# A change to a kernel

A Trainium2 kernel in raw Bass. Each change is traced through the code before it is run; then its result is given, and at the end why.

## The kernel

This version passes the check below. Parts that the changes do not touch are left out, as marked.

~~~python
from contextlib import ExitStack
import concourse.bass as bass
from concourse import mybir
F32 = mybir.dt.float32
I32 = mybir.dt.int32
BF16 = mybir.dt.bfloat16
ALU = mybir.AluOpType
ACT = mybir.ActivationFunctionType
AX = mybir.AxisListType
P = 128
NEG = -9.0e15
EPS = 1e-5
# ... lines 13 to 19 left out
def scope(nc, ctx):
    def sb(name, shape, dt=F32):
        return ctx.enter_context(nc.sbuf_tensor(name, shape, dt))
    def ps(name, shape, dt=F32):
        return ctx.enter_context(nc.psum_tensor(name, shape, dt))
    def sem(name):
        return ctx.enter_context(nc.semaphore(name))
# ... lines 27 to 123 left out
    solve(eng, [dict(w, cand=w["round_cand"])], n_seg, HALVINGS[1], EXTRACTIONS[1])
# ... lines 125 to 136 left out
    eng.match_replace(out=w["work"][:, :], in_to_replace=w["hit8"][:, :], in_values=src, imm_value=BIG_E)
# ... lines 138 to 221 left out
def layer0(nc, d, dims, H, ident):
    N, NP, T = dims
    PAIRS = T // 2
    CH = 512
    SEG = (128, 32)
    SEGS = [-(-NP // g) for g in SEG]
    NC = -(-NP // CH)
# ... lines 229 to 233 left out
    with ExitStack() as ctx:
        sb, ps, sem = scope(nc, ctx)
# ... lines 236 to 239 left out
        adj = [sb(f"adj{i}", [P, NP]) for i in range(2)]
# ... lines 241 to 244 left out
        rowmax, negmax, inv_sum, inv_kept = ([w[n] for w in works] for n in ("rowmax", "negmax", "inv_sum", "inv_kept"))
# ... lines 246 to 250 left out
        gate = sb("gate", [P, 1])
# ... lines 252 to 258 left out
        tr = [ps(f"tr{i}", [P, CH]) for i in range(2)]
# ... lines 260 to 263 left out
        loaded = sem("l0_loaded")
        consts, zeroed = sem("l0_consts"), sem("l0_zeroed")
        adj_loaded = [sem(f"l0_adj_loaded{i}") for i in range(2)]
        adj_free = sem("l0_adj_free")
# ... lines 268 to 274 left out
        tr_ready = sem("l0_tr_ready")
# ... lines 276 to 280 left out
        inv_ready = sem("l0_inv_ready")
# ... lines 282 to 292 left out
        def seq(step, p, slot):
            return (p + step * PAIRS) * 2 + slot
        def over_pairs(eng, pair):
            with eng.Fori(0, (PAIRS - 1) // 2) as pp:
                pair(pp * 2, 0, False)
                pair(pp * 2 + 1, 1, False)
            for p in range((PAIRS - 1) // 2 * 2, PAIRS):
                pair(p, p % 2, p + 1 == PAIRS)
        def chunk(step, p, slot, c):
            return step * STEP_CH + PROJ + (p * 2 + slot) * NC + c
        with nc.Block() as block:
# ... lines 304 to 363 left out
                    def pair(p, b, last):
                        add_self(p, 0)
                        add_self(p, 1)
                        if not last:
                            give_q(p + 1, 0)
                            give_q(p + 1, 1)
                        give_rows(p, 0)
                        give_rows(p, 1)
                        give_attended(p, 0)
                        give_attended(p, 1)
# ... lines 374 to 377 left out
            def _(eng):
# ... lines 379 to 384 left out
                for step in range(2):
                    xf = XR[0] if step == 0 else XR[2]
                    xa = XR[0] if step == 0 else XR[1]
                    def project(which, lhsT, rhs, c):
                        n = step * STEP_CH + which * NC + c
                        eng.wait_ge(lg_free, n + 1)
                        eng.matmul(lg[n % 2][0:DA, 0:rhs.shape[1]], lhsT, rhs, start=True, stop=True)\
                           .then_inc(lg_ready, 1)
                    def logits(p, k):
                        eng.wait_ge(qs_ready, seq(step, p, k) + 1)
                        for c in range(NC):
                            n = chunk(step, p, k, c)
                            bank = chunk(step, 0, k, c) % 2
                            sl = cols(c, N)
                            eng.wait_ge(lg_free, n + 1)
                            eng.matmul(lg[bank][:, 0:sl.stop - sl.start], qs[k][:, :], kT[:, sl],
                                       start=True, stop=True).then_inc(lg_ready, 1)
                        eng.drain()
                        eng.sem_inc(qs_free, 1)
                    def rows(p, k):
                        eng.wait_ge(adj_loaded[k], (p + step * PAIRS + 1) * 16)
                        eng.wait_ge(rawR_ready, seq(step, p, k) + 1)
                        for j in range(T):
                            mm = eng.matmul(accR[:, :], adj[k][:, j * P:(j + 1) * P], xf[:, j, :],
# ... lines 409 to 416 left out
                    def attend(p, b, k):
                        t = seq(step, p, k)
                        eng.wait_ge(w_ready, t + 1)
                        def turn(c):
                            sl = cols(c)
                            for j in range(sl.start // P, sl.stop // P):
                                o = j * P - sl.start
                                mm = eng.transpose(tr[(k * NC + c) % 2][:, o:o + P],
                                                   e[b][k][:, j * P:(j + 1) * P], ident[:, :])
                            mm.then_inc(tr_ready, 1)
                        turn(0)
                        for c in range(NC):
# ... lines 429 to 433 left out
                            sl = cols(c)
                            for j in range(sl.start // P, sl.stop // P):
                                o = j * P - sl.start
                                mm = eng.matmul(accA[:, :], wT[(k * NC + c) % 2][:, o:o + P], xa[:, j, 0:P],
# ... lines 438 to 454 left out
                    def pair(p, b, last):
                        rows(p, 0)
                        rows(p, 1)
                        if not last:
                            logits(p + 1, 0)
                            logits(p + 1, 1)
                        rows_transposed(p, 0)
                        rows_transposed(p, 1)
                        for k in range(2):
                            attend(p, b, k)
                            update(p, k)
# ... lines 466 to 478 left out
            def _(eng):
                eng.sem_inc(lg_free, 2)
                for copied in (rawR_ready, xTR_ready, zs_ready, rowA_ready):
                    eng.sem_inc(copied, 1)
                for step in range(2):
                    def project(which, dst, c):
                        n = step * STEP_CH + which * NC + c
                        eng.wait_ge(lg_ready, n + 1)
                        sl = cols(c)
                        eng.activation(dst[:, sl], lg[n % 2][0:DA, 0:sl.stop - sl.start], ACT.Copy)\
                           .then_inc(lg_free, 1)
                    def copy_logits(p, b, k):
                        for c in range(NC):
                            sl = cols(c, N)
                            eng.wait_ge(lg_ready, chunk(step, p, k, c) + 1)
                            eng.activation(e[b][k][:, sl], lg[chunk(step, 0, k, c) % 2][:, 0:sl.stop - sl.start],
                                           ACT.Copy).then_inc(lg_free, 1)
                    def exps(p, b, k):
                        eng.wait_ge(negmax_ready, seq(step, p, k) + 1)
                        eng.activation(e[b][k][:, 0:N], e[b][k][:, 0:N], ACT.Exp, bias=negmax[k][:, :],
                                       accum_out=works[k]["total"][:, :])
# ... lines 500 to 503 left out
                    def copy_rows(p, k):
                        t = seq(step, p, k)
                        eng.wait_ge(accR_ready, t + 1)
                        eng.activation(rawR[k][:, :], accR[:, :], ACT.Copy).then_inc(rawR_ready, 1)
                    def copy_rows_transposed(p, k):
                        t = seq(step, p, k)
                        eng.wait_ge(xtR_ready, t + 1)
                        eng.activation(xTR[k][:, :], xt[:, 0, :], ACT.Copy).then_inc(xTR_ready, 1)
                    def copy_attended(p, k):
                        t = seq(step, p, k)
                        for c in range(NC):
                            sl = cols(c)
                            n = t * NC + c
                            eng.wait_ge(tr_ready, n + 1)
                            eng.wait_ge(wT_free, n + 1)
                            eng.activation(wT[(k * NC + c) % 2][:, 0:sl.stop - sl.start],
                                           tr[(k * NC + c) % 2][:, 0:sl.stop - sl.start],
                                           ACT.Copy).then_inc(wT_ready, 1)
# ... lines 522 to 525 left out
                        eng.activation(xTA[k][:, :], xt[:, 1, :], ACT.Copy).then_inc(xTA_ready, 1)
                        eng.wait_ge(z_ready, t + 1)
                        eng.activation(zs[k][:, :], zp[:, :], ACT.Copy).then_inc(zs_ready, 1)
                    def pair(p, b, last):
# ... lines 530 to 550 left out
            def _(eng):
                flag = eng.alloc_register("open_flag")
# ... lines 553 to 565 left out
                for step in range(2):
                    def tops(p, b, k):
                        eng.wait_ge(lg_free, 2 + chunk(step, p, k, NC - 1) + 1)
# ... lines 569 to 575 left out
                    def select(p, b, k):
                        top_p_select(eng, works[k], e[b][k][:, :], NP, flag, regs)
                        eng.reciprocal(inv_kept[k][:, :], works[k]["kept"][:, :]).then_inc(w_ready, 1)
                    def pair(p, b, last):
                        eng.wait_ge(e_ready, seq(step, p, 1) + 1)
                        start_search(eng, works, SEGS[step], HALVINGS[step], EXTRACTIONS[step])
                        spread_flags(eng, works)
                        select(p, b, 0)
                        for r in range(2):
                            eng.wait_ge(sum_ready, seq(step, p, r) + 1)
                            eng.reciprocal(inv_sum[r][:, :], rawR[r][:, P:P + 1]).then_inc(inv_ready, 1)
                        if not last:
                            tops(p + 1, 1 - b, 0)
                            tops(p + 1, 1 - b, 1)
                        select(p, b, 1)
# ... lines 591 to 593 left out
def layernorm_rows(eng, x, sq, stat, rstd, std_ready, var_ready, turn, T):
# ... lines 595 to 606 left out
    eng.tensor_scalar(stat[:, :], stat[:, :], 1.0 / P, EPS, ALU.mult, ALU.add).then_inc(var_ready, 1)
    eng.wait_ge(std_ready, turn)
# ... lines 609 to 616 left out
def normalize(nc, d, dims, H):
    N, NP, T = dims
    with ExitStack() as ctx:
        sb, ps, sem = scope(nc, ctx)
        X = sb("ln_x", [P, T, P])
# ... lines 622 to 626 left out
        loaded, var_ready, std_ready = sem("ln_loaded"), sem("ln_var_ready"), sem("ln_std_ready")
        with nc.Block() as block:
            @block.sync
            def _(eng):
                eng.dma_start(X[:, :, :], d["x_rows"]).then_inc(loaded, 16)
                eng.dma_start(g[:, :], d["ln_g"].partition_broadcast(P)).then_inc(loaded, 16)
                eng.dma_start(b[:, :], d["ln_b"].partition_broadcast(P)).then_inc(loaded, 16)
            @block.scalar
            def _(eng):
                roots(eng, stat, std_ready, var_ready, 2)
            @block.vector
            def _(eng):
                def over_tiles(v):
                    return v[:, :].unsqueeze(1).to_broadcast([P, T, P])
                layernorm_rows(eng, H, sq, stat, rstd, std_ready, var_ready, 1, T)
                eng.wait_ge(loaded, 48)
                eng.tensor_tensor(H[:, :, :], H[:, :, :], over_tiles(g), ALU.mult)
                eng.drain()
                eng.tensor_tensor(H[:, :, :], H[:, :, :], over_tiles(b), ALU.add)
                eng.drain()
                eng.tensor_tensor(H[:, :, :], H[:, :, :], X[:, :, :], ALU.add)
                eng.drain()
                layernorm_rows(eng, H, sq, stat, rstd, std_ready, var_ready, 2, T)
def graph_sums(nc, d, dims, H, ident, diag, epm, negs):
    N, NP, T = dims
    HEADS = 3
    BUFS = 4
    with ExitStack() as ctx:
        sb, ps, sem = scope(nc, ctx)
# ... lines 656 to 658 left out
        adj = [sb(f"g_adj{i}", [P, NP]) for i in range(BUFS)]
        pos = [sb(f"pos{i}", [P, NP], BF16) for i in range(2)]
        neg = [sb(f"neg{i}", [P, NP], BF16) for i in range(2)]
        dblock = [sb(f"dblock{i}", [P, P]) for i in range(2)]
        dsum = [sb(f"dsum{i}", [P, 1]) for i in range(2)]
        WT = sb("gat_WT_s", [P, HEADS, P])
        av = sb("gat_a_s", [P, HEADS, 2])
        V = sb("V", [P, 3, HEADS])
# ... lines 667 to 678 left out
        loaded = sem("g_loaded")
        adj_loaded = [sem(f"g_adj_loaded{i}") for i in range(BUFS)]
        adj_free = sem("g_adj_free")
# ... lines 682 to 689 left out
        NC = -(-T // 4)
# ... lines 691 to 696 left out
        with nc.Block() as block:
            @block.sync
            def _(eng):
                eng.dma_start(WT[:, :, :], d["gat_WT"]).then_inc(loaded, 16)
                eng.dma_start(av[:, :, :], d["gat_a"]).then_inc(loaded, 16)
                def load(r, q):
                    t = r * BUFS + q
                    eng.wait_ge(adj_free, t + 1)
                    eng.dma_start(adj[q][:, :], d["adjT"][bass.ds(t * P, P), :]).then_inc(adj_loaded[q], 16)
                over_tiles(eng, load)
                eng.wait_ge(sums_copied, T + 2)
                eng.dma_start(d["nsT"], nsT[:, :]).then_inc(stored, 16)
                eng.wait_ge(stored, 16)
            @block.tensor
            def _(eng):
                eng.sem_inc(adj_free, BUFS)
                eng.sem_inc(mask_free, 2)
                for c in range(NC):
                    if c >= 2:
                        eng.wait_ge(hT_ready, c - 1)
                    for j in range(4 * c, min(4 * c + 4, T)):
                        mm = eng.transpose(tp[c % 2][:, (j % 4) * P:(j % 4 + 1) * P], H[:, j, :], ident[:, :])
                    mm.then_inc(hT_turned, 1)
                eng.wait_ge(loaded, 32)
                for h in range(HEADS):
                    mm = eng.matmul(vp[:, h, :], WT[:, h, :], av[:, h, :], start=True, stop=True)
                mm.then_inc(v_summed, 1)
                eng.wait_ge(hT_ready, NC)
                eng.wait_ge(v_ready, 1)
                for j in range(T):
                    mm = eng.matmul(yp[:, j, :], hT[:, j * P:(j + 1) * P], V[:, :, :].rearrange("p a b -> p (a b)"),
                                    start=True, stop=True)
                mm.then_inc(y_summed, 1)
                eng.wait_ge(y_ready, 1)
                eng.wait_ge(ones_ready, 1)
                def tile(r, q):
# ... lines 733 to 735 left out
                    for j in range(T):
                        mm = eng.matmul(sp[k], H[:, j, :], adj[q][:, j * P:(j + 1) * P],
                                        start=(j == 0), stop=(j == T - 1))
                    mm.then_inc(adj_free, 1)
                    for j in range(T):
                        sl = slice(j * P, (j + 1) * P)
# ... lines 742 to 751 left out
            def _(eng):
                eng.sem_inc(sums_copied, 2)
                for c in range(NC):
                    n = min(512, NP - c * 512)
                    eng.wait_ge(hT_turned, c + 1)
                    eng.activation(hT[:, c * 512:c * 512 + n], tp[c % 2][:, 0:n], ACT.Copy).then_inc(hT_ready, 1)
# ... lines 758 to 767 left out
            def _(eng):
                eng.memset(ones[:, :], 1.0).then_inc(ones_ready, 1)
                eng.wait_ge(v_summed, 1)
                for part in range(3):
                    mm = eng.tensor_copy(V[:, part, :], vp[:, :, part % 2])
                mm.then_inc(v_ready, 1)
# ... lines 774 to 782 left out
                eng.tensor_tensor(y0[:, :, :], y1[:, :, :], Y[:, :, 1, :], ALU.subtract)
                eng.drain()
                eng.tensor_copy(Y[:, :, 2, :], y0[:, :, :]).then_inc(y_ready, 1)
                def masks(r, q):
                    t, k = r * BUFS + q, q % 2
                    eng.wait_ge(adj_loaded[q], (r + 1) * 16)
                    block_ = adj[q][:, bass.ds(t * P, P)]
                    eng.tensor_tensor(dblock[k][:, :], block_, ident[:, :], ALU.mult)
                    eng.drain()
                    eng.tensor_tensor(block_, block_, dblock[k][:, :], ALU.subtract)
                    eng.tensor_reduce(dsum[k][:, :], dblock[k][:, :], AX.X, ALU.add)
                    eng.drain()
                    eng.tensor_copy(diag[:, bass.ds(t, 1)], dsum[k][:, :])
                    eng.wait_ge(mask_free, t + 1)
                    eng.tensor_scalar(pos[k][:, :], adj[q][:, :], 0.0, None, ALU.is_gt)
                    eng.tensor_scalar(neg[k][:, :], adj[q][:, :], 0.0, None, ALU.is_lt)
                    eng.drain()
                    eng.sem_inc(mask_ready, 1)
                over_tiles(eng, masks)
                eng.wait_ge(sums_copied, T + 2)
                eng.tensor_tensor(esum[:, :, :], raw[:, :, 0:6], raw[:, :, 6:12], ALU.add)
                eng.drain()
# ... lines 805 to 822 stand in the diff
        W = sb("gat_W_s", [P, HEADS, P])
        dblock = sb("a_dblock", [P, P])
# ... lines 825 to 850 stand in the diff
        acc_ready = sem("a_acc_ready")
        rows_ready = sem("a_rows_ready")
        rt_ready = sem("a_rt_ready")
# ... lines 854 to 1012 stand in the diff
                regs = [eng.alloc_register(f"neg_group{q}") for q in range(4)]
                eng.memset(w["flags"][:, :], 0.0)
                eng.drain()
# ... lines 1016 to 1071 stand in the diff
        ones = sb("ones_all", [P, P])
        O = sb("O", [P, T, P])
        sq = sb("o_sq", [P, T, P])
        stat = sb("o_stat", [P, T])
        rstd = sb("o_rstd", [P, T])
        h = [sb(f"h_pair{b}", [P, 2, P]) for b in range(2)]
        sT = [[sb(f"sT{g}{b}", [P, 2, P]) for b in range(2)] for g in range(2)]
# ... lines 1079 to 1083 left out
        tp = ps("o_tp", [P, 2, P])
        gp = ps("o_gp", [P, G, 4 * P])
        loaded, ones_ready = sem("o_loaded"), sem("o_ones_ready")
# ... lines 1087 to 1095 left out
        def in_pairs(make, eng):
            with eng.Fori(0, PAIRS // 2) as pp:
                make(pp * 2, 0)
                make(pp * 2 + 1, 1)
            if PAIRS % 2:
                make(PAIRS - 1, (PAIRS - 1) % 2)
        with nc.Block() as block:
            @block.sync
            def _(eng):
                for g, name in enumerate(("edge", "node")):
                    eng.dma_start(Wi[g][:, :], d[f"{name}_WihT"]).then_inc(loaded, 16)
                    eng.dma_start(Wh[g][:, :], d[f"{name}_WhhT"]).then_inc(loaded, 16)
                eng.wait_ge(ones_ready, 1)
                for g, name in enumerate(("edge", "node")):
                    eng.dma_start(bias[g][0:1, 0:3 * P], d[f"{name}_bih"]).then_inc(loaded, 16)
# ... lines 1111 to 1116 stand in the diff
                   .then_inc(stored, 16)
                if N % P:
                    eng.dma_start(d["out"][whole * P:N, :], H[0:N % P, whole, :]).then_inc(stored, 16)
                eng.wait_ge(stored, 32 if N % P else 16)
# ... lines 1121 to 1127 stand in the diff
                    eng.tensor_copy(sT[0][b][:, :, :].rearrange("p a b -> p (a b)"), nsT[:, bass.ds(p * 2 * P, 2 * P)])
                    eng.tensor_copy(sT[1][b][:, :, :].rearrange("p a b -> p (a b)"), gsT[:, bass.ds(p * 2 * P, 2 * P)])
                    eng.drain()
                    eng.sem_inc(tiles_ready, 1)
# ... lines 1132 to 1138 stand in the diff
                    for k in range(2):
                        mm = eng.transpose(tp[:, k, :], h[b][:, k, :], ident[:, :])
                    mm.then_inc(tp_ready, 1)
                    RZ, NN = slice(0, 2 * P), slice(2 * P, 3 * P)
                    eng.wait_ge(hT_ready, p + 1)
                    for k in range(2):
                        eng.wait_ge(gates_used, p * 2 + k + 1)
                        for g in range(2):
                            out = gp[:, k * 2 + g, :]
                            rzp, inp, hnp = out[:, 0:2 * P], out[:, 2 * P:3 * P], out[:, 3 * P:4 * P]
                            eng.matmul(rzp, ones[:, :], bias[g][:, 0:2 * P], start=True, stop=False)
                            eng.matmul(rzp, sT[g][b][:, k, :], Wi[g][:, RZ], start=False, stop=False)
                            eng.matmul(rzp, hTt[:, k, :], Wh[g][:, RZ], start=False, stop=True)
                            eng.matmul(inp, ones[:, :], bias[g][:, 2 * P:3 * P], start=True, stop=False)
                            eng.matmul(inp, sT[g][b][:, k, :], Wi[g][:, NN], start=False, stop=True)
                            eng.matmul(hnp, ones[:, :], bias[g][:, 3 * P:4 * P], start=True, stop=False)
                            mm = eng.matmul(hnp, hTt[:, k, :], Wh[g][:, NN], start=False, stop=True)
                        mm.then_inc(gates_summed, 1)
                in_pairs(sums, eng)
            @block.scalar
            def _(eng):
                def gates(p, b):
                    eng.wait_ge(tp_ready, p + 1)
                    eng.activation(hTt[:, :, :], tp[:, :, :], ACT.Copy).then_inc(hT_ready, 1)
                    eng.wait_ge(mixed, p + 1)
                    for k in range(2):
                        G2 = slice(k * 2, k * 2 + 2)
                        eng.wait_ge(gates_summed, p * 2 + k + 1)
                        eng.activation(rz[:, G2, :], gp[:, G2, 0:2 * P], ACT.Sigmoid).then_inc(rz_ready, 1)
                        eng.wait_ge(arg_ready, p * 2 + k + 1)
                        eng.activation(new[:, G2, :], arg[:, G2, :], ACT.Sigmoid, scale=2.0).then_inc(new_ready, 1)
                in_pairs(gates, eng)
                roots(eng, stat, std_ready, var_ready, 1)
            @block.vector
            def _(eng):
# ... lines 1174 to 1180 left out
                def states(p, b):
# ... lines 1182 to 1200 left out
                    eng.tensor_tensor(O[:, bass.ds(p * 2, 2), :], mix[:, 0:G:2, :], mix[:, 1:G:2, :], ALU.add)
# ... lines 1202 to 1205 left out
                eng.tensor_tensor(O[:, :, :], O[:, :, :], diag[:, :].unsqueeze(2).to_broadcast([P, T, P]), ALU.mult)
                eng.drain()
                eng.tensor_tensor(H[:, :, :], H[:, :, :], O[:, :, :], ALU.add)
                eng.drain()
                layernorm_rows(eng, H, sq, stat, rstd, std_ready, var_ready, 1, T)
                eng.sem_inc(normed, 1)
def program(nc, d, dims):
    N, NP, T = dims
    with ExitStack() as ctx:
        sb, ps, sem = scope(nc, ctx)
        H = sb("H", [P, T, P])
        ident = sb("ident", [P, P])
        layer0(nc, d, dims, H, ident)
        normalize(nc, d, dims, H)
        diag = sb("diag", [P, T])
# ... lines 1221 to 1229 stand in the diff
    import numpy as np
    import concourse.bacc as bacc
    from concourse.bass_utils import run_bass_kernel_spmd
    c = np.ascontiguousarray
    N, D = x.shape
    T = -(-N // P)
    T += T % 2
    NP = T * P
    rows = np.concatenate([x] + [x[-1:]] * (NP - N), axis=0)
    adj_rows = np.zeros((NP, NP), adj.dtype)
    adj_rows[:N, :N] = adj
    arrays = {
        "x_rows": rows,
        "x_t": c(rows.T),
        "adj": adj_rows,
        "adjT": c(adj_rows.reshape(T, P, T, P).transpose(0, 3, 2, 1)).reshape(NP, NP),
# ... lines 1246 to 1251 left out
        "edge_bih": L1_gnn_edge_bih.reshape(1, -1), "edge_bhh": L1_gnn_edge_bhh.reshape(1, -1),
        "node_WihT": c(L1_gnn_node_Wih.T), "node_WhhT": c(L1_gnn_node_Whh.T),
        "node_bih": L1_gnn_node_bih.reshape(1, -1), "node_bhh": L1_gnn_node_bhh.reshape(1, -1),
    }
    arrays = {f"in_{name}": c(a) for name, a in arrays.items()}
    nc = bacc.Bacc("TRN2", target_bir_lowering=False, num_devices=1)
# ... lines 1258 to 1263 stand in the diff
    return r.results[0]["out_rows"]
~~~

## The check

Each version is built for the chip and then run in the instruction-level simulator with its race detector on. The run must end, and the outputs must be finite and agree with the reference within bounds. A version can fail by a data race, a semaphore race, a deadlock, NaN or inf, wrong values, a read of memory that it has not written, or a refusal by the build. The simulator fills memory that was never written with NaN and refuses most reads of bytes that still belong to an earlier tile.

## Change 1, to the kernel above

~~~diff
--- before.py
+++ after.py
@@ -805,18 +805,21 @@
                 eng.tensor_tensor(esum[:, :, :], esum[:, :, :], raw[:, :, 12:18], ALU.add)
                 eng.drain()
                 eng.scalar_tensor_tensor(epm[:, :, :], esum[:, :, :], 0.2, esum[:, :, :], ALU.mult, ALU.max)
-def attention(nc, d, dims, H, ident, epm, negs, gsT):
+def attention(nc, d, dims, H, ident, epm, negs):
     N, NP, T = dims
     HEADS = 3
     PAIRS = T // 2
     NC = -(-NP // 512)
-    HALF = NP // 2
+    PER_PAIR = 2 * HEADS * NC
+    BANKS = 6
     RING = 3
+    LEAD = BANKS - 1
+    order = [(k, h) for k in range(2) for h in range(HEADS)]
     with ExitStack() as ctx:
         sb, ps, sem = scope(nc, ctx)
         EB = sb("EB", [P, 2 * HEADS, NP])
         adj = [sb(f"a_adj{i}", [P, NP]) for i in range(2)]
-        off = sb("off", [P, NP])
+        adjT = sb("a_adjT", [P, NP])
         negmask = sb("negmask", [P, NP], mybir.dt.uint8)
         prob = [sb(f"prob{i}", [P, NP]) for i in range(HEADS)]
         pT = [sb(f"pT{i}", [P, 512]) for i in range(RING)]
@@ -825,26 +828,25 @@
         mx = [sb(f"a_mx{i}", [P, 1]) for i in range(HEADS)]
         gate = sb("a_gate", [P, 1])
         negmax = [sb(f"a_negmax{i}", [P, 1]) for i in range(HEADS)]
-        den = [sb(f"a_den{i}", [P, 2]) for i in range(HEADS)]
+        den = [sb(f"a_den{i}", [P, 1]) for i in range(HEADS)]
         inv = [sb(f"a_inv{i}", [P, 1]) for i in range(HEADS)]
         rows = sb("a_rows", [P, P])
         rowsT = sb("a_rowsT", [P, HEADS, P])
+        gs = [sb(f"a_gs{i}", [P, P]) for i in range(2)]
         w = {"flags": sb("a_flags", [P, 32]), "flags_t": sb("a_flags_t", [P, 32]),
              "flag_max": sb("a_flag_max", [P, 1]), "flag_int": sb("a_flag_int", [P, 1], I32)}
-        tr = [ps(f"a_tr{i}", [P, 512]) for i in range(RING)]
+        tr = [ps(f"a_tr{i}", [P, 512]) for i in range(BANKS)]
         acc = ps("a_acc", [P, P])
-        rt = ps("a_rt", [P, P])
-        sup = ps("a_sup", [P, P])
+        rs = ps("a_rs", [P, 2, P])
+        rt, sup = rs[:, 0, :], rs[:, 1, :]
         loaded = sem("a_loaded")
         adj_loaded = [sem(f"a_adj_loaded{i}") for i in range(2)]
-        adj_free = sem("a_adj_free")
-        prob_free = sem("a_prob_free")
-        eb_turned, eb_ready = sem("a_eb_turned"), sem("a_eb_ready")
-        diag_out = sem("a_diag_out")
+        adjT_loaded = [sem(f"a_adjT_loaded{c}") for c in range(NC)]
+        eb_turned = sem("a_eb_turned")
+        eb_copied = [sem(f"a_eb_copied{i}") for i in range(2)]
         logit_ready = sem("a_logit_ready")
         exp_ready = sem("a_exp_ready")
         inv_ready = sem("a_inv_ready")
-        weight_ready = sem("a_weight_ready")
         tr_ready = sem("a_tr_ready")
         pT_ready = sem("a_pT_ready")
         pT_free = sem("a_pT_free")
@@ -854,159 +856,167 @@
         rowsT_ready = sem("a_rowsT_ready")
         sup_ready = sem("a_sup_ready")
         sup_copied = sem("a_sup_copied")
-        def seq(p, k, h):
-            return (p * 2 + k) * HEADS + h
-        def ring(k, h, c):
-            return ((k * HEADS + h) * NC + c) % RING
+        gs_stored = sem("a_gs_stored")
+        EB_GROUPS = 2 * HEADS * NC
+        def width(c):
+            return min(512, NP - c * 512)
+        def blocks(c):
+            return range(4 * c, min(4 * c + 4, T))
+        def seq(p, n):
+            return p * 2 * HEADS + n
+        def chunk(p, g):
+            return p * PER_PAIR + g
+        def over_pairs(eng, pair):
+            pair(0, True, False)
+            with eng.Fori(1, PAIRS - 1) as p:
+                pair(p, False, False)
+            pair(PAIRS - 1, False, True)
         with nc.Block() as block:
             @block.sync
             def _(eng):
+                eng.dma_start(adj[0][:, :], d["adj"][0:P, :]).then_inc(adj_loaded[0], 16)
                 eng.dma_start(W[:, :, :], d["gat_W"]).then_inc(loaded, 16)
+                eng.dma_start(adj[1][:, :], d["adj"][P:2 * P, :]).then_inc(adj_loaded[1], 16)
+                for c in range(NC):
+                    sl = slice(c * 512, c * 512 + width(c))
+                    eng.dma_start(adjT[:, sl], d["adjT"][0:P, sl]).then_inc(adjT_loaded[c], 16)
+                def after(p, k, more_rows, more_turned):
+                    if more_rows:
+                        eng.wait_ge(logit_ready, seq(p, k * HEADS + HEADS - 1) + 1)
+                        eng.dma_start(adj[k][:, :], d["adj"][bass.ds((p * 2 + k + 2) * P, P), :])\
+                           .then_inc(adj_loaded[k], 16)
+                    if more_turned:
+                        for c in range(NC):
+                            sl = slice(c * 512, c * 512 + width(c))
+                            eng.wait_ge(pT_ready, chunk(p, (k * HEADS + HEADS - 1) * NC + c) + 1)
+                            eng.dma_start(adjT[:, sl], d["adjT"][bass.ds((p * 2 + k + 1) * P, P), sl])\
+                               .then_inc(adjT_loaded[c], 16)
+                with eng.Fori(0, PAIRS - 1) as p:
+                    after(p, 0, True, True)
+                    after(p, 1, True, True)
+                after(PAIRS - 1, 0, False, True)
+            @block.gpsimd
+            def _(eng):
                 with eng.Fori(0, PAIRS) as p:
                     for k in range(2):
-                        eng.wait_ge(adj_free, p * 2 + k + 1)
-                        eng.dma_start(adj[k][:, :], d["adj"][bass.ds((p * 2 + k) * P, P), :])\
-                           .then_inc(adj_loaded[k], 16)
+                        t = p * 2 + k
+                        eng.wait_ge(sup_copied, t + 1)
+                        eng.dma_start(d["gsT"][:, bass.ds(t * P, P)], gs[k][:, :]).then_inc(gs_stored, 16)
+                eng.wait_ge(gs_stored, 16 * T)
             @block.tensor
             def _(eng):
-                eng.sem_inc(prob_free, 3)
-                eng.sem_inc(pT_free, RING)
-                eng.sem_inc(sup_ready, 1)
-                for g in range(2 * HEADS * NC):
+                for g in range(EB_GROUPS):
                     h, c = g // NC, g % NC
                     if g >= 2:
-                        eng.wait_ge(eb_ready, g - 1)
-                    for j in range(4 * c, min(4 * c + 4, T)):
+                        eng.wait_ge(eb_copied[g % 2], g // 2)
+                    for j in blocks(c):
                         mm = eng.transpose(tr[g % 2][:, (j % 4) * P:(j % 4 + 1) * P],
                                            epm[:, j, h:h + 1].to_broadcast([P, P]), ident[:, :])
                     mm.then_inc(eb_turned, 1)
-                eng.wait_ge(eb_ready, 2 * HEADS * NC)
+                for i in range(2):
+                    eng.wait_ge(eb_copied[i], EB_GROUPS // 2)
                 eng.wait_ge(loaded, 16)
-                def finish(p, k, h):
-                    q = seq(p, k, h)
-                    eng.wait_ge(rows_ready, q + 2)
-                    eng.wait_ge(rowsT_ready, q + 1)
-                    eng.transpose(rt[:, :], rows[:, :], ident[:, :]).then_inc(rt_ready, 1)
+                def turn(p, g, first, last_read):
+                    if g >= PER_PAIR:
+                        p, g = p + 1, g - PER_PAIR
+                    n, c = g // NC, g % NC
+                    if c == 0:
+                        eng.wait_ge(exp_ready, seq(p, n) + 1)
+                    if not (first and g < BANKS):
+                        eng.wait_ge(pT_ready, chunk(p, g) - BANKS + 1)
+                    for j in blocks(c):
+                        mm = eng.transpose(tr[g % BANKS][:, (j % 4) * P:(j % 4 + 1) * P],
+                                           prob[order[n][1]][:, j * P:(j + 1) * P], ident[:, :])
+                        if last_read and j == 4 * c and len(blocks(c)) > 1:
+                            mm.then_inc(pT_free, 1)
+                    mm.then_inc(tr_ready, 1)
+                def turn_rows(p, n):
+                    q = seq(p, n)
+                    eng.wait_ge(rows_ready, q + 1)
+                    if order[n][1] == 0:
+                        eng.wait_ge(sup_copied, p * 2 + order[n][0])
+                    eng.wait_ge(rowsT_ready, q)
+                    eng.transpose(rt, rows[:, :], ident[:, :]).then_inc(rt_ready, 1)
+                def project(p, n):
+                    k, h = order[n]
                     if h == HEADS - 1:
-                        eng.wait_ge(rowsT_ready, q + 2)
-                        eng.wait_ge(sup_copied, p * 2 + k + 1)
+                        t = p * 2 + k
+                        eng.wait_ge(rowsT_ready, seq(p, n) + 1)
+                        eng.wait_ge(sup_copied, t)
                         for g in range(HEADS):
-                            mm = eng.matmul(sup[:, :], W[:, g, :], rowsT[:, g, :],
+                            mm = eng.matmul(sup, W[:, g, :], rowsT[:, g, :],
                                             start=(g == 0), stop=(g == HEADS - 1))
                         mm.then_inc(sup_ready, 1)
-                def head(p, k, h, before):
-                    q = seq(p, k, h)
-                    eng.wait_ge(weight_ready, q + 1)
-                    def turn(c):
-                        for j in range(4 * c, min(4 * c + 4, T)):
-                            mm = eng.transpose(tr[ring(k, h, c)][:, (j % 4) * P:(j % 4 + 1) * P],
-                                               prob[h][:, j * P:(j + 1) * P], ident[:, :])
-                        mm.then_inc(tr_ready, 1)
-                    for c in range(RING - 1):
-                        turn(c)
-                    for c in range(NC):
-                        if c + RING - 1 < NC:
-                            turn(c + RING - 1)
-                        if c == 3 and before is not None:
-                            finish(*before)
-                        eng.wait_ge(pT_ready, q * NC + c + 1)
-                        if c == 0:
-                            eng.wait_ge(rows_ready, q + 1)
-                        for j in range(4 * c, min(4 * c + 4, T)):
-                            mm = eng.matmul(acc[:, :], pT[ring(k, h, c)][:, (j % 4) * P:(j % 4 + 1) * P],
+                def pair(p, first, last):
+                    for g in range(PER_PAIR):
+                        n, c = g // NC, g % NC
+                        if g + LEAD < PER_PAIR or not last:
+                            turn(p, g + LEAD, first and g + LEAD < PER_PAIR, c == 0 and not (first and g == 0))
+                        before = None if first and n == 0 else (p, n - 1) if n else (p - 1, len(order) - 1)
+                        if before is not None and c == 3:
+                            turn_rows(*before)
+                        if before is not None and c == NC - 1:
+                            project(*before)
+                        eng.wait_ge(pT_ready, chunk(p, g) + 1)
+                        if c == 0 and before is not None:
+                            eng.wait_ge(rows_ready, seq(p, n))
+                        for j in blocks(c):
+                            mm = eng.matmul(acc[:, :], pT[g % RING][:, (j % 4) * P:(j % 4 + 1) * P],
                                             H[:, j, :], start=(j == 0), stop=(j == T - 1))
-                            if c + RING == NC and j == 4 * c:
-                                mm.then_inc(prob_free, 1)
-                        if c == NC - 1:
-                            mm.then_inc(acc_ready, 1)
-                            eng.drain()
-                            eng.sem_inc(pT_free, 1)
-                        else:
-                            mm.then_inc(pT_free, 1)
-                def pair(p, before):
-                    for k in range(2):
-                        for h in range(HEADS):
-                            head(p, k, h, before)
-                            before = (p, k, h)
-                pair(0, None)
-                with eng.Fori(1, PAIRS) as p:
-                    pair(p, (p - 1, 1, HEADS - 1))
-                finish(PAIRS - 1, 1, HEADS - 1)
+                        mm.then_inc(acc_ready if c == NC - 1 else pT_free, 1)
+                for g in range(LEAD):
+                    turn(0, g, True, False)
+                over_pairs(eng, pair)
+                turn_rows(PAIRS - 1, len(order) - 1)
+                project(PAIRS - 1, len(order) - 1)
             @block.scalar
             def _(eng):
-                for copied in (rows_ready, rowsT_ready, sup_copied):
-                    eng.sem_inc(copied, 1)
-                for g in range(2 * HEADS * NC):
+                for g in range(0, EB_GROUPS, 2):
                     h, c = g // NC, g % NC
-                    n = min(512, NP - c * 512)
                     eng.wait_ge(eb_turned, g + 1)
-                    eng.activation(EB[:, h, c * 512:c * 512 + n], tr[g % 2][:, 0:n], ACT.Copy)\
-                       .then_inc(eb_ready, 1)
-                def exp(p, k, h, part):
-                    sl = slice(0, HALF) if part == 0 else slice(HALF, NP)
-                    if part == 0:
-                        eng.wait_ge(logit_ready, seq(p, k, h) + 1)
-                    eng.activation(prob[h][:, sl], prob[h][:, sl], ACT.Exp, bias=negmax[h][:, :],
-                                   accum_out=den[h][:, part:part + 1])
-                    if part == 1:
-                        eng.drain()
-                        eng.sem_inc(exp_ready, 1)
-                def finish(p, k, h):
-                    q = seq(p, k, h)
+                    eng.activation(EB[:, h, c * 512:c * 512 + width(c)], tr[g % 2][:, 0:width(c)], ACT.Copy)\
+                       .then_inc(eb_copied[0], 1)
+                def exp(p, n):
+                    if n >= len(order):
+                        p, n = p + 1, n - len(order)
+                    h = order[n][1]
+                    eng.wait_ge(logit_ready, seq(p, n) + 1)
+                    eng.activation(prob[h][:, :], prob[h][:, :], ACT.Exp, bias=negmax[h][:, :],
+                                   accum_out=den[h][:, :])
+                    eng.drain()
+                    eng.sem_inc(exp_ready, 1)
+                def copy_rows(p, n):
+                    eng.wait_ge(acc_ready, seq(p, n) + 1)
+                    eng.wait_ge(inv_ready, seq(p, n) + 1)
+                    eng.activation(rows[:, :], acc[:, :], ACT.Copy, scale=inv[order[n][1]][:, :])\
+                       .then_inc(rows_ready, 1)
+                def copy_turned(p, n):
+                    k, h = order[n]
                     t = p * 2 + k
-                    eng.wait_ge(rt_ready, q + 1)
+                    eng.wait_ge(rt_ready, seq(p, n) + 1)
                     if h == 0:
+                        eng.wait_ge(sup_ready, t)
+                    eng.activation(rowsT[:, h, :], rt, ACT.Copy).then_inc(rowsT_ready, 1)
+                    if h == HEADS - 1:
                         eng.wait_ge(sup_ready, t + 1)
-                    eng.activation(rowsT[:, h, :], rt[:, :], ACT.Copy).then_inc(rowsT_ready, 1)
-                    if h == HEADS - 1:
-                        eng.wait_ge(sup_ready, t + 2)
-                        eng.activation(gsT[:, bass.ds(t * P, P)], sup[:, :], ACT.Copy, scale=1.0 / HEADS)
+                        eng.wait_ge(gs_stored, 16 * t - 16 * k)
+                        eng.activation(gs[k][:, :], sup, ACT.Copy, scale=1.0 / HEADS)
                         eng.drain()
                         eng.sem_inc(sup_copied, 1)
-                def copies(p, k, h, before, ahead):
-                    q = seq(p, k, h)
-                    for c in range(NC):
-                        n = min(512, NP - c * 512)
-                        eng.wait_ge(tr_ready, q * NC + c + 1)
-                        eng.wait_ge(pT_free, q * NC + c + 1)
-                        eng.activation(pT[ring(k, h, c)][:, 0:n], tr[ring(k, h, c)][:, 0:n], ACT.Copy)\
-                           .then_inc(pT_ready, 1)
-                        if c == 4 and before is not None:
-                            finish(*before)
-                        if c in (1, 3) and ahead is not None:
-                            exp(*ahead, c // 2)
-                    eng.wait_ge(acc_ready, q + 1)
-                    eng.wait_ge(inv_ready, q + 1)
-                    eng.activation(rows[:, :], acc[:, :], ACT.Copy, scale=inv[h][:, :]).then_inc(rows_ready, 1)
-                order = [(k, h) for k in range(2) for h in range(HEADS)]
-                AHEAD = 2
-                def pair(p, before, last):
-                    for n, (k, h) in enumerate(order):
-                        if n + AHEAD < len(order):
-                            ahead = (p, *order[n + AHEAD])
-                        else:
-                            ahead = None if last else (p + 1, *order[n + AHEAD - len(order)])
-                        copies(p, k, h, before, ahead)
-                        before = (p, k, h)
-                for n in range(AHEAD):
-                    exp(0, *order[n], 0)
-                    exp(0, *order[n], 1)
-                pair(0, None, False)
-                with eng.Fori(1, PAIRS - 1) as p:
-                    pair(p, (p - 1, 1, HEADS - 1), False)
-                pair(PAIRS - 1, (PAIRS - 2, 1, HEADS - 1), True)
-                finish(PAIRS - 1, 1, HEADS - 1)
-            @block.gpsimd
-            def _(eng):
-                eng.sem_inc(adj_free, 2)
-                with eng.Fori(0, PAIRS) as p:
-                    for k in range(2):
-                        for h in range(HEADS):
-                            eng.wait_ge(exp_ready, seq(p, k, h) + 1)
-                            eng.tensor_tensor(prob[h][:, :], prob[h][:, :], adj[k][:, :], ALU.mult)
-                            eng.drain()
-                            eng.sem_inc(weight_ready, 1)
-                        eng.sem_inc(adj_free, 1)
+                def pair(p, first, last):
+                    for n in range(len(order)):
+                        before = None if first and n == 0 else (p, n - 1) if n else (p - 1, len(order) - 1)
+                        if before is not None:
+                            copy_rows(*before)
+                        if n + 2 < len(order) or not last:
+                            exp(p, n + 2)
+                        if before is not None:
+                            copy_turned(*before)
+                exp(0, 0)
+                exp(0, 1)
+                over_pairs(eng, pair)
+                copy_rows(PAIRS - 1, len(order) - 1)
+                copy_turned(PAIRS - 1, len(order) - 1)
             @block.vector
             def _(eng):
                 flag = eng.alloc_register("negative_flag")
@@ -1016,56 +1026,80 @@
                 eng.tensor_reduce(w["flags"][:, 0:1], negs[:, :], AX.X, ALU.max)
                 spread_flags(eng, [w])
                 load_flag(eng, w, flag, regs)
-                eng.wait_ge(eb_ready, 2 * HEADS * NC)
-                def without_diagonal(p, k):
+                for g in range(1, EB_GROUPS, 2):
+                    h, c = g // NC, g % NC
+                    eng.wait_ge(eb_turned, g + 1)
+                    eng.tensor_copy(EB[:, h, c * 512:c * 512 + width(c)], tr[g % 2][:, 0:width(c)])\
+                       .then_inc(eb_copied[1], 1)
+                eng.drain()
+                eng.wait_ge(eb_copied[0], EB_GROUPS // 2)
+                def masks(p, k):
                     eng.wait_ge(adj_loaded[k], (p + 1) * 16)
+                    eng.memset(gate[:, :], 0.0)
                     block_ = adj[k][:, bass.ds((p * 2 + k) * P, P)]
-                    eng.tensor_tensor(dblock[:, :], block_, ident[:, :], ALU.mult)
-                    eng.drain()
-                    eng.tensor_tensor(block_, block_, dblock[:, :], ALU.subtract)
-                    eng.drain()
-                    eng.tensor_scalar(off[:, :], adj[k][:, :], 0.0, NEG, ALU.is_le, ALU.mult)
-                    eng.drain()
-                def logits(p, k, h):
-                    eng.wait_ge(prob_free, seq(p, k, h) + 1)
+                    with eng.If(eng.snap(flag) > 0):
+                        eng.tensor_tensor(dblock[:, :], block_, ident[:, :], ALU.mult)
+                        eng.drain()
+                        eng.tensor_tensor(block_, block_, dblock[:, :], ALU.subtract)
+                        eng.drain()
+                        eng.tensor_scalar(negmask[:, :], adj[k][:, :], 0.0, None, ALU.is_lt)
+                        eng.drain()
+                    eng.tensor_scalar(adj[k][:, :], adj[k][:, :], 0.0, NEG, ALU.is_le, ALU.mult)
+                    eng.drain()
+                    eng.scalar_tensor_tensor(block_, ident[:, :], NEG, block_, ALU.mult, ALU.min)
+                    eng.drain()
+                def logits(p, n, early):
+                    if n >= len(order):
+                        p, n = p + 1, n - len(order)
+                    k, h = order[n]
+                    if h == 0:
+                        masks(p, k)
+                    if not early:
+                        eng.wait_ge(tr_ready, (seq(p, n) - 2) * NC)
                     eng.memset(gate[:, :], 0.0)
-                    eng.tensor_tensor_reduce(prob[h][:, :], off[:, :], EB[:, h, :], 1.0, -3.0e38,
+                    eng.tensor_tensor_reduce(prob[h][:, :], adj[k][:, :], EB[:, h, :], 1.0, -3.0e38,
                                              ALU.add, ALU.max, mx[h][:, :])
                     eng.drain()
                     with eng.If(eng.snap(flag) > 0):
-                        eng.tensor_scalar(negmask[:, :], adj[k][:, :], 0.0, None, ALU.is_lt)
-                        eng.drain()
                         eng.copy_predicated(prob[h][:, :], negmask[:, :], EB[:, HEADS + h, :])
                         eng.drain()
                         eng.tensor_reduce(mx[h][:, :], prob[h][:, :], AX.X, ALU.max)
                         eng.drain()
                     eng.tensor_scalar(negmax[h][:, :], mx[h][:, :], -1.0, None, ALU.mult)\
                        .then_inc(logit_ready, 1)
-                def inverse(p, k, h):
-                    eng.wait_ge(exp_ready, seq(p, k, h) + 1)
-                    eng.tensor_reduce(inv[h][:, :], den[h][:, :], AX.X, ALU.add)
-                    eng.drain()
-                    eng.reciprocal(inv[h][:, :], inv[h][:, :]).then_inc(inv_ready, 1)
-                def pair(p, before):
-                    for k in range(2):
-                        for h in range(HEADS):
-                            if h == 0:
-                                without_diagonal(p, k)
-                            logits(p, k, h)
-                            if before is not None:
-                                inverse(*before)
-                            before = (p, k, h)
-                pair(0, None)
-                with eng.Fori(1, PAIRS) as p:
-                    pair(p, (p - 1, 1, HEADS - 1))
-                inverse(PAIRS - 1, 1, HEADS - 1)
-def gates_and_output(nc, d, dims, H, ident, diag, gsT):
+                def weigh(p, n, first):
+                    k, h = order[n]
+                    for c in range(NC):
+                        g = n * NC + c
+                        eng.wait_ge(tr_ready, chunk(p, g) + 1)
+                        if h == 0:
+                            eng.wait_ge(adjT_loaded[c], (p * 2 + k + 1) * 16)
+                        if not (first and g < RING):
+                            eng.wait_ge(pT_free, chunk(p, g) - RING + 1)
+                        eng.tensor_tensor(pT[g % RING][:, 0:width(c)], tr[g % BANKS][:, 0:width(c)],
+                                          adjT[:, c * 512:c * 512 + width(c)], ALU.mult).then_inc(pT_ready, 1)
+                def inverse(p, n):
+                    eng.wait_ge(exp_ready, seq(p, n) + 1)
+                    if not (isinstance(p, int) and p == 0 and n < HEADS):
+                        eng.wait_ge(rows_ready, seq(p, n) - HEADS + 1)
+                    eng.reciprocal(inv[order[n][1]][:, :], den[order[n][1]][:, :]).then_inc(inv_ready, 1)
+                def pair(p, first, last):
+                    for n in range(len(order)):
+                        if n + 2 < len(order) or not last:
+                            logits(p, n + 2, first and n == 0)
+                        inverse(p, n)
+                        weigh(p, n, first)
+                logits(0, 0, True)
+                logits(0, 1, True)
+                over_pairs(eng, pair)
+def gates_and_output(nc, d, dims, H, ident, diag):
     N, NP, T = dims
     PAIRS = T // 2
     G = 4
     with ExitStack() as ctx:
         sb, ps, sem = scope(nc, ctx)
         nsT = sb("o_nsT", [P, NP])
+        gsT = sb("o_gsT", [P, NP])
         Wi = [sb(f"Wi{g}", [P, 3 * P]) for g in range(2)]
         Wh = [sb(f"Wh{g}", [P, 3 * P]) for g in range(2)]
         bias = [sb(f"bias{g}", [P, 4 * P]) for g in range(2)]
@@ -1111,6 +1145,7 @@
                     eng.dma_start(bias[g][1:2, 0:2 * P], d[f"{name}_bhh"][:, 0:2 * P]).then_inc(loaded, 16)
                     eng.dma_start(bias[g][1:2, 3 * P:4 * P], d[f"{name}_bhh"][:, 2 * P:3 * P]).then_inc(loaded, 16)
                 eng.dma_start(nsT[:, :], d["nsT"]).then_inc(loaded, 16)
+                eng.dma_start(gsT[:, :], d["gsT"]).then_inc(loaded, 16)
                 eng.wait_ge(normed, 1)
                 whole = N // P
                 eng.dma_start(d["out"][0:whole * P, :].rearrange("(t p) d -> p t d", p=P), H[:, 0:whole, :])\
@@ -1121,7 +1156,7 @@
             @block.gpsimd
             def _(eng):
                 eng.sem_inc(tiles_free, 2)
-                eng.wait_ge(loaded, 16 * 11)
+                eng.wait_ge(loaded, 16 * 12)
                 def give(p, b):
                     eng.wait_ge(tiles_free, p + 1)
                     eng.tensor_copy(h[b][:, :, :], H[:, bass.ds(p * 2, 2), :])
@@ -1132,7 +1167,7 @@
                 in_pairs(give, eng)
             @block.tensor
             def _(eng):
-                eng.wait_ge(loaded, 16 * 11)
+                eng.wait_ge(loaded, 16 * 12)
                 eng.wait_ge(ones_ready, 1)
                 def sums(p, b):
                     eng.wait_ge(tiles_ready, p + 1)
@@ -1221,9 +1256,8 @@
         epm = sb("epm", [P, T, 6])
         negs = sb("negs", [P, T])
         graph_sums(nc, d, dims, H, ident, diag, epm, negs)
-        gsT = sb("gsT", [P, NP])
-        attention(nc, d, dims, H, ident, epm, negs, gsT)
-        gates_and_output(nc, d, dims, H, ident, diag, gsT)
+        attention(nc, d, dims, H, ident, epm, negs)
+        gates_and_output(nc, d, dims, H, ident, diag)
 def kernel(x, adj, L0_gnn_W1, L0_gnn_W2, L0_gnn_W3, L0_gnn_U1, L0_gnn_U2, L0_gnn_ln_g, L0_gnn_ln_b,
            L1_gnn_gat_W, L1_gnn_gat_a, L1_gnn_edge_Wih, L1_gnn_edge_Whh, L1_gnn_edge_bih, L1_gnn_edge_bhh,
            L1_gnn_node_Wih, L1_gnn_node_Whh, L1_gnn_node_bih, L1_gnn_node_bhh):
@@ -1258,6 +1292,7 @@
     d = {name[3:]: nc.dram_tensor(name, a.shape, F32, kind="ExternalInput").ap() for name, a in arrays.items()}
     d["x_rows"] = d["x_rows"].rearrange("(t p) d -> p t d", p=P)
     d["nsT"] = nc.dram_tensor("nsT_scratch", (P, NP), F32, kind="Internal").ap()
+    d["gsT"] = nc.dram_tensor("gsT_scratch", (P, NP), F32, kind="Internal").ap()
     d["out"] = nc.dram_tensor("out_rows", (N, D), F32, kind="ExternalOutput").ap()
     program(nc, d, (N, NP, T))
     r = run_bass_kernel_spmd(nc, [arrays], core_ids=[0])
~~~

### Trace

1. The hunks, in order.
 - `attention` signature and constants: drops `gsT` and `HALF`; adds `PER_PAIR`, `BANKS = 6`, `LEAD = 5`, `order`.
 - Buffers: `off` gone; `adjT`, `gs[0..1]` new; `den` is one column; `tr` grows to 6 PSUM tensors; `rt` and `sup` become halves of `rs`.
 - Semaphores: `adj_free`, `prob_free`, `weight_ready`, `eb_ready`, `diag_out` gone; `adjT_loaded[c]`, `eb_copied[0..1]`, `gs_stored` new.
 - Sync: loads `adj[k]` and, by chunk, `adjT`. Gpsimd: stores `gs[k]` to DRAM and no longer multiplies.
 - Tensor: transposes run five chunks ahead; `pT_free` is partly raised by a transpose.
 - Scalar: even EB copies, whole-row exp, row copies, `gs`. Vector: odd EB copies, in-place masks, `weigh`.
 - `gates_and_output`: own `gsT`, loaded from DRAM, count 12. `program`/`kernel`: scratch `gsT`.

2. Space. PSUM: 6 `tr` of 2 KiB, `acc`, `rs`: eight banks if each takes one. `rs` is 1 KiB, so it fits one bank. SBUF: `off` and the global `gsT` go, `adjT` and 1 KiB of `gs` come, so it falls by nearly one row buffer. In the last phase `gsT` merely moves.

3. EB phase. N is not printed; NC = 6, T = 22 serves as trial (36 groups). PE group 2 waits `eb_copied[0] >= 1`, group 3 `eb_copied[1] >= 1`, group 35 `eb_copied[1] >= 17`; each count means all earlier groups in that bank were copied. Before the main transposes both must be 18. Vector drains its own copies and waits `eb_copied[0]` before logits. Each semaphore has one incrementer, so no mixing.

4. Chunk ring on PE. Iteration G issues transpose G+5 into bank (G+5)%6 = (G-1)%6, waiting `pT_ready >= G`; weigh 0..G-1 have then finished. The first five plus G=0's chunk 5 fill six untouched banks. First trip of the loop: p=1, g=0, G=36 waits for 36. PER_PAIR is a multiple of 6 and 3, so `g % BANKS` and `g % RING` agree across pairs. Last pair: g=30 turns 35; from 31 on none.

5. Does `pT_free` lose counts where `acc_ready` takes the increment? Chunk 5's last matmul raises `acc_ready`; at G=6 `turn(…, last_read=True)` has its first transpose raise `pT_free`. The Trainium skill's TensorE page says MATMULs start and complete in program order, and a transpose is a MATMUL, so this implies chunk 5's reads ended. T is even, so a chunk has 2 or 4 blocks and the first transpose differs from the one raising `tr_ready`. Weigh 8 waits `pT_free >= 6`, i.e. chunks 0..5. At g=0 of p=1 the increment covers chunk 35 of the previous pair. At the last pair g=30, 35 < 36, so the turn exists. The turn there needs only `pT_ready >= G`, which the preceding iteration already waited for. No cycle.

6. With NC = 5 instead, the last head's `c == 0` turn would be absent (25+5 = 30). Weigh 27 wants 25 counts, and chunk 25's own increment supplies the 25th. Completion in program order still means chunk 24 ended. No stop there either, though a count is lost.

7. `prob` and logits. Logits m waits `tr_ready >= (m-2)*NC`: heads 0..m-3 fully transposed, the last readers of `prob[m%3]`. At vector step n, m = n+2 asks n*NC, which weigh(n-1) already met. The three early calls use heads 0, 1, 2, untouched buffers. `negmax` and `den` from head m-3: the transposes follow `exp_ready`, and inverse(m-3) precedes on the same queue, with drains between.

8. Cycle across engines. Vector n: logits(n+2), inverse(n), weigh(n). Scalar n: rows(n-1), exp(n+2), turned(n-1). PE in head n at c=1 needs exp(n+1), done in scalar step n-1 before `copy_turned(n-2)`. PE head n at c=0 waits `rows_ready >= n`, given by scalar step n after `copy_turned(n-2)`, whose `rt` came in head n-1 at c=3. For h=2, `copy_turned(2)` needs `sup_ready`, raised in head 3 at c=5; head 4's exp was done in step 2 and head 5's in step 3 before that wait. Inverse(n) asks `rows_ready >= n-2`. All of these point backward.

9. `rt` and `sup` in one bank. The Trainium skill's PSUM page makes a PE write beside an ACT read in one bank and quadrant a collision. Transpose h=0 waits `sup_copied >= t`; transposes h=1,2 wait `rowsT_ready >= q`; `project` waits `rowsT_ready >= seq+1`. ACT reads `sup` after `sup_ready >= t+1`, and the next `rt` write waits `sup_copied`. Only one accumulation group is open there, so bit clearing is harmless. `rowsT[:, 0]` is rewritten after `sup_ready >= t`. `rows` is rewritten after `rt_ready`, and `acc` after `rows_ready`.

10. `adj`. `masks` turns it into the penalty in place. The reload waits `logit_ready` for head 2 of the tile, past a drain. Load counts 16(p+1) with one DMA in flight. Sync order at pair p: adj[0], adjT, adj[1], adjT. Vector n=4 needs adj[0]'s reload, issued once head 2's logits exist (step 0), before sync blocks on `pT_ready`. Next pair's n=1 needs adj[1], issued after head 2's weigh and logits 5. Final: p = PAIRS-2, k=1 loads row tile T-1, in bounds.

11. `adjT`. Chunk c reloads after `pT_ready` of head (k,2) chunk c, the last reader; weigh at h=0 waits (2p+k+1)*16 on that chunk's own semaphore. Layout: `transpose(0, 3, 2, 1)` puts column-within-block on partitions and row last, matching the transposed `prob` block. The multiply has one PSUM and one SBUF input on Vector, which is legal.

12. Does the unremoved diagonal in `adjT` change values? `scalar_tensor_tensor(block_, ident, NEG, block_, mult, min)` gives NEG on the diagonal, and off it min(-0, penalty) keeps the penalty. exp of about -9e15 is 0, so the product is 0. A row with no off-diagonal positive or negative entry would get probability near 1/NP on the diagonal, times adj's self entry, where the old code gave 0. Padded rows have zero adj. Whether a real isolated row exists rests on unprinted inputs; the effect would be small per row.

13. Negative branch: `negmask` is made after diagonal removal and before the in-place overwrite, and used by all three heads before the next `masks`. `gate` memsets are separated by drains.

14. `gs_stored`. Both k wait 32p; k=0 passes it before DMA 2p is issued, so partial counts of a later DMA cannot fill it. Gpsimd ends on 16T, which is complete. `gates_and_output` loads 4+6+1+1 = 12, matching `16 * 12`. The DRAM read sits in a later Block, as `nsT`'s does, after the final wait.

15. Waits of zero appear (`rowsT_ready >= 0`, `gs_stored >= 0`, `sup_ready >= 0`). They hold at once if the builder takes them; the Trainium skill does not say.

16. Weighing: no certain fault. The riskiest new access is vector's rewrite of `pT` after a head's last chunk, closed by the first transpose's `then_inc(pT_free, 1)` and PE's program-order completion. Residual doubt: isolated rows, and the detector's view of that ordering. The forecast is a pass.

Verdict before the run: it passes the check (chance of passing: 82 in 100).

### Result

The version passed the check.

## Why change 1 passed

A near version failed with a data race:

~~~text
PsumBankConflict: PSUM bank conflict (core 0): PE WRITE(a_acc) and the earlier Activation READ(a_acc) both use PSUM bank 6, partitions 0-31, and nothing orders them: the earlier instruction is Activation instruction #1246 and engine PE is only synchronized with Activation instructions through #1244.
Prior Instruction I-19020 : ACT Activation wait:S[a_inv_ready]>=1 out=[dt.float32@a_rows_set:[[128, 128], [1, 128]]] in=[dt.float32@a_acc_set:[[256, 128], [1, 128]], 0, dt.float32@a_inv0_set:[[1, 128], [1, 1]], 0] func=ActivationFunctionType.Copy  update:S[a_rows_ready]++1
[cut]
~~~

From that version to this one:

~~~diff
--- before.py
+++ after.py
@@ -837,5 +837,5 @@
              "flag_max": sb("a_flag_max", [P, 1]), "flag_int": sb("a_flag_int", [P, 1], I32)}
         tr = [ps(f"a_tr{i}", [P, 512]) for i in range(BANKS)]
-        acc = ps("a_acc", [P, 2, P])
+        acc = ps("a_acc", [P, P])
         rs = ps("a_rs", [P, 2, P])
         rt, sup = rs[:, 0, :], rs[:, 1, :]
@@ -934,4 +934,6 @@
                     q = seq(p, n)
                     eng.wait_ge(rows_ready, q + 1)
+                    if order[n][1] == 0:
+                        eng.wait_ge(sup_copied, p * 2 + order[n][0])
                     eng.wait_ge(rowsT_ready, q)
                     eng.transpose(rt, rows[:, :], ident[:, :]).then_inc(rt_ready, 1)
@@ -957,8 +959,8 @@
                             project(*before)
                         eng.wait_ge(pT_ready, chunk(p, g) + 1)
-                        if c == 0 and not (first and n < 2):
-                            eng.wait_ge(rows_ready, seq(p, n) - 1)
+                        if c == 0 and before is not None:
+                            eng.wait_ge(rows_ready, seq(p, n))
                         for j in blocks(c):
-                            mm = eng.matmul(acc[:, n % 2, :], pT[g % RING][:, (j % 4) * P:(j % 4 + 1) * P],
+                            mm = eng.matmul(acc[:, :], pT[g % RING][:, (j % 4) * P:(j % 4 + 1) * P],
                                             H[:, j, :], start=(j == 0), stop=(j == T - 1))
                         mm.then_inc(acc_ready if c == NC - 1 else pT_free, 1)
@@ -987,5 +989,5 @@
                     eng.wait_ge(acc_ready, seq(p, n) + 1)
                     eng.wait_ge(inv_ready, seq(p, n) + 1)
-                    eng.activation(rows[:, :], acc[:, n % 2, :], ACT.Copy, scale=inv[order[n][1]][:, :])\
+                    eng.activation(rows[:, :], acc[:, :], ACT.Copy, scale=inv[order[n][1]][:, :])\
                        .then_inc(rows_ready, 1)
                 def copy_turned(p, n):
~~~

The tightest place is `acc`, one PSUM bank that PE fills for a head and ACT then copies out. It holds because PE, at chunk 0 of every head but the first, runs `eng.wait_ge(rows_ready, seq(p, n))`. `rows_ready` has one incrementer, the copy activation itself, so that value means every earlier copy has finished reading `acc`.

The near version split `acc` into two halves, `acc[:, n % 2, :]`, in the same bank, and waited only for `seq(p, n) - 1`, with no wait at all for `first and n < 2`. Its message names `PE WRITE(a_acc)` against `Activation READ(a_acc)`, both in bank 6, partitions 0-31. The read waits `a_inv_ready>=1`, uses `a_inv0` and has `acc` offset 0, so it is head 0's copy; the write is likely head 1's first matmul into the other half.

The deciding rule is the skill's PSUM page: engines must be kept apart by bank and quadrant, not by address. The message applies the same rule. The wait, one count higher and now run at head 1 too, removes that overlap. The added `sup_copied` wait guards `rs`, which the message does not name.

On a chip. No chip run of this version is shown, and a pass in the simulator leaves that open.

The trace in hindsight. The forecast was right. Step 8's "waits `rows_ready >= n`" with step 9's "`acc` after `rows_ready`" covers the deciding access, though in a clause, and step 16 ranked `pT` as riskier.

Step 4 is false: "fill six untouched banks". `tr[0]` and `tr[1]` were written and read in the EB phase; the two waits for `EB_GROUPS // 2` free them, as step 3 found.

The pass settles step 15 (zero waits build) and step 16's doubt about the detector. Step 12's isolated rows are settled only as agreement within bounds on these inputs. The trial NC = 6 in step 3 was a guess, since the shape is not printed.

To carry over. When a change splits or shares a PSUM tensor between a PE write and an ACT read, check that the write waits for every earlier read in that bank and quadrant, even where the columns are disjoint.
